# A change to a kernel

A Trainium2 kernel in raw Bass. Each change is traced through the code before it is run; then its result is given, and at the end why.

## The inputs

From the reference program:

~~~python
kernel_name = 'mk_gnn_preln_d4_gnn_r32_5ce2f7'
~~~

The reference program's inputs, by name, type and shape:

~~~text
x: float32 [50000, 256]
src: int32 [50000]
dst: int32 [50000]
edge_attr_2: float32 [50000, 2]
edge_weight: float32 [50000]
L0_gnn_W: float32 [256, 256]
L0_gnn_b: float32 [256]
L0_gnn_mag_w: float32 [1, 256]
L0_gnn_mag_b: float32 [1]
L0_gnn_attn_w: float32 [1, 512]
L1_gnn_w_nbr: float32 [256, 256]
L1_gnn_w_own: float32 [256, 256]
L1_gnn_bias: float32 [256]
L2_gnn_W_s: float32 [256, 256]
L2_gnn_W_t: float32 [256, 256]
L2_gnn_W_attn: float32 [1, 256]
L2_gnn_W_fc: float32 [256, 256]
L2_gnn_b_fc: float32 [256]
L3_gnn_W_forward: float32 [64, 256]
L3_gnn_W_reverse: float32 [64, 256]
L3_gnn_attn_forward: float32 [1, 4, 64]
~~~

## The kernel

This version passes the check below. Parts that the changes do not touch are left out, as marked.

~~~python
from contextlib import ExitStack
import concourse.bass as bass
from concourse import mybir
ALU = mybir.AluOpType
ACT = mybir.ActivationFunctionType
AX = mybir.AxisListType
F32 = mybir.dt.float32
BF16 = mybir.dt.bfloat16
I32 = mybir.dt.int32
P = 128
U = 8
R = 16
BANKS = 8
D = 256
# ... lines 15 to 18 left out
    def sb(self, name, shape, dt=F32):
        return self.ctx.enter_context(self.nc.sbuf_tensor(f"{self.name}_{name}", shape, dt))
    def ps(self, name, shape, dt=F32):
        return self.ctx.enter_context(self.nc.psum_tensor(f"{self.name}_{name}", shape, dt))
    def sem(self, name):
        self.sems.append(self.nc.alloc_semaphore(f"{self.name}_{name}"))
        return self.sems[-1]
    def sem_per_slot(self, name, n=U):
        return [self.sem(f"{name}{j}") for j in range(n)]
# ... lines 28 to 31 left out
def peeled(engine, count, body):
    body(0, True)
    if count > 1:
        with engine.Fori(1, count) as i:
            body(i, False)
class Chain:
    def __init__(self, engine, sem):
        self.engine, self.sem, self.n = engine, sem, 0
# ... lines 40 to 43 left out
def columns(t, c, n=1):
    return t[:, bass.ds(c, n)]
def constants(nc, k):
    ph = Phase(nc, "const")
    ramp_i = ph.sb("ramp_i", [P, k.TC], I32)
    filled, s_done = ph.sem("filled"), ph.sem("done")
    with nc.Block() as block:
        @block.gpsimd
        def _(pool):
            nc.gpsimd.memset(k.ones[:], 1.0).then_inc(filled, 1)
            nc.gpsimd.iota(ramp_i[:], pattern=[[1, k.TC]], base=0, channel_multiplier=0).then_inc(filled, 1)
            pool.wait_ge(filled, 2)
            nc.gpsimd.affine_select(out=k.ident[:], in_=k.ones[:], compare_op=ALU.is_equal, fill=0.0, base=0,
                                    pattern=[[-1, P]], channel_multiplier=1).then_inc(s_done, 1)
            nc.gpsimd.affine_select(out=k.before[:], in_=k.ones[:], compare_op=ALU.is_gt, fill=0.0, base=0,
                                    pattern=[[1, P]], channel_multiplier=-1).then_inc(s_done, 1)
        @block.vector
        def _(dve):
            nc.vector.memset(k.pos_i[:], 0).then_inc(s_done, 1)
            dve.wait_ge(filled, 2)
            nc.vector.tensor_copy(k.ramp[:], ramp_i[:]).then_inc(s_done, 1)
            dve.wait_ge(s_done, 4)
            nc.vector.tensor_copy(k.ident_bf[:], k.ident[:]).then_inc(s_done, 1)
    ph.close()
def load_edges(nc, k, a, rows):
    ph = Phase(nc, "load")
    E, TC, B = k.E, k.TC, k.TC // P
# ... lines 71 to 80 left out
    preset, landed, cast, turn, s_done = (ph.sem(n) for n in ("preset", "landed", "cast", "turn", "done"))
    step, summed, rows_made, rows_put = (ph.sem(n) for n in ("step", "summed", "rows_made", "rows_put"))
# ... lines 83 to 98 left out
        def _(pool):
            nc.gpsimd.iota(prev_i[:], pattern=[[P * P, B]], base=-1, channel_multiplier=P).then_inc(preset, 1)
            for t in raw_i:
                nc.gpsimd.iota(t[:], pattern=[[P * P, B], [1, P]], base=0, channel_multiplier=P).then_inc(preset, 1)
# ... lines 103 to 144 left out
        def _(pe):
            pe.wait_ge(cast, 4)
            pe.wait_ge(landed, n_landed)
            for n, t in enumerate([raw[0], raw[1], raw[2], part[0], part[1]]):
                for b in range(B):
                    ins = nc.tensor.transpose(turned[n][:, b * P:(b + 1) * P], t[:, b, :], k.ident[:])
                ins.then_inc(turn, 1)
            pe.wait_ge(step, 4)
            nc.tensor.matmul(p_falls[0:1, 0:1], most[:], k.ones[:, 0:1], start=True, stop=True).then_inc(summed, 1)
    ph.close()
def rank_phase(nc, k, name, key, payload, width, target, only_if):
    ph = Phase(nc, name)
    NI, NT, NTH = k.NT // U, k.NT, k.NT
# ... lines 158 to 176 left out
    turned, copied, same, masked = ph.sem("turned"), ph.sem("copied"), ph.sem("same"), ph.sem("masked")
    ranked, added, advanced, picked_n = ph.sem("ranked"), ph.sem("added"), ph.sem("advanced"), ph.sem("picked_n")
    index_ready, row_ready, turn_pool = ph.sem("index_ready"), ph.sem("row_ready"), ph.sem("turn_pool")
# ... lines 180 to 322 left out
def rank_sources(nc, k, pos_out, ends, score):
    ph = Phase(nc, "rank_src")
    NT, NTH, BLOCKS, FOUR, TWO = k.NT, k.NT, k.NT // U, 4, 2 * U
# ... lines 326 to 336 left out
    take_src, take_dst = ph.sb("take_src", [P, TWO], I32), ph.sb("take_dst", [P, TWO], I32)
    of_src, of_dst = ph.sb("of_src", [P, TWO, 2]), ph.sb("of_dst", [P, TWO, 2])
# ... lines 339 to 344 left out
    turned, copied_b, copied, same, masked = (ph.sem(n) for n in ("turned", "copied_b", "copied", "same", "masked"))
    ranked, added, snapped, picked_n, rank_kept = (ph.sem(n) for n in ("ranked", "added", "snapped", "picked_n", "rank_kept"))
    indexed, scored, turn_pool = ph.sem("indexed"), ph.sem("scored"), ph.sem("turn_pool")
    got = ph.sem_per_slot("got", 2)
# ... lines 349 to 366 left out
    with nc.Block() as block:
# ... lines 368 to 417 left out
        def _(pe):
# ... lines 419 to 433 left out
            def turn(t, j):
                after(pe, copied, t - 1)
                nc.tensor.transpose(p_turn[j % 2][:, 0:P],
                                    at_low[:, bass.ds(t, 1), :].rearrange("p o f -> p (o f)"), k.ident_bf[:]).then_inc(turned, 1)
# ... lines 438 to 442 left out
            def rank(t, j):
                pe.wait_ge(copied, t + 1)
# ... lines 445 to 453 left out
        def _(act):
            act.wait_ge(prefix, 1)
            def snap(t, j):
                after(act, added, t)
                after(act, ranked, t - FOUR + 1)
                nc.scalar.copy(starts[j % FOUR][:], p_run[:, 0:NTH]).then_inc(snapped, 1)
            def copies(t, j):
                act.wait_ge(turned, t + 1)
                after(act, same, t - FOUR + 1)
                nc.scalar.copy(low_tb[j % FOUR][:], p_turn[j % 2][:, 0:P]).then_inc(copied_b, 1)
                after(act, ranked, t - U + 1)
                nc.scalar.copy(low_t[j][:], p_turn[j % 2][:, 0:P]).then_inc(copied, 1)
# ... lines 466 to 502 stand in the diff
    B = whole.shape[1]
    fields = keys.shape[1]
    got = ph.sb("got", [P, B, width, fields])
    key = got[:, :, :, field]
    prev, nxt = ph.sb("prev", [P, B]), ph.sb("next", [P, B])
    preset, landed, s_done = ph.sem("preset"), ph.sem("landed"), ph.sem("done")
    table = keys.rearrange("(r w) c -> r w c", w=width)
# ... lines 510 to 513 left out
    with nc.Block() as block:
        @block.sync
        def _(sp):
            sp.wait_ge(preset, 3)
            for b in range(B):
                r, n = b * P, min(P, rows - b * P)
                sp.dma_start(got[0:n, b, :, :].rearrange("r w c -> r (w c)"),
                             table[r:r + n, :, :].rearrange("r w c -> r (w c)")).then_inc(landed, 16)
# ... lines 522 to 543 left out
def segment_reduce(nc, k, name, val, same_prev, same_next, whole, op, out):
    ph = Phase(nc, name)
    B, W = whole.shape[1], val.shape[2]
    most = op == "max"
    none = -FAR if most else 0.0
    step, join = (ALU.add, ALU.max) if most else (ALU.mult, ALU.add)
    go_f, go_b, go_w = ph.sb("go_f", [P, B, W]), ph.sb("go_b", [P, B, W]), ph.sb("go_w", [P, B])
    fwd, bwd = ph.sb("fwd", [P, B, W]), ph.sb("bwd", [P, B, W])
    ends = ph.sb("ends", [P, 6, B])
# ... lines 553 to 558 left out
    step_done, ends_out, rows_in = ph.sem("step"), ph.sem("ends_out"), ph.sem("rows_in")
# ... lines 560 to 614 left out
def sorted_edges(nc, k, sorted_rows, dst_keys):
    ph = Phase(nc, "sorted")
    B, NT = k.TC // P, k.NT
    got = ph.sb("got", [P, B, P, 5])
    field = [{1: k.dst_row, 2: k.weight_row}[n] if n in (1, 2) else ph.sb(f"field{n}", [P, B, P]) for n in range(5)]
    turned = [ph.ps(f"turned{n}", [P, B * P]) for n in range(5)]
    preset, landed, split, turn, s_done, kept = (ph.sem(n) for n in ("preset", "landed", "split", "turn", "done", "kept"))
# ... lines 622 to 636 left out
        def _(dve):
            nc.vector.memset(got[:], 0.0).then_inc(preset, 1)
            dve.wait_ge(landed, 16 * B)
            for n in range(5):
                nc.vector.tensor_copy(field[n][:], got[:, :, :, n]).then_inc(split, 1)
            for n in range(5):
                dve.wait_ge(turn, n + 1)
                nc.vector.tensor_copy(k.fields[:, :, n], turned[n][:]).then_inc(s_done, 1)
        @block.tensor
        def _(pe):
            for n in range(5):
                pe.wait_ge(split, n + 1)
                for b in range(B):
                    ins = nc.tensor.transpose(turned[n][:, b * P:(b + 1) * P], field[n][:, b, :], k.ident[:])
                ins.then_inc(turn, 1)
    ph.close()
def edge_columns(nc, k):
    ph = Phase(nc, "columns")
    step = ph.sem("step")
    with nc.Block() as block:
        @block.vector
        def _(dve):
            chain = Chain(dve, step)
            chain(nc.vector.tensor_copy(k.src_i[:], k.fields[:, :, 0]))
            chain(nc.vector.tensor_copy(k.dst_i[:], k.fields[:, :, 1]))
# ... lines 662 to 666 left out
        self.engine, self.sem, self.base, self.n, self.each = engine, sem, turn * each, 0, each
# ... lines 668 to 672 left out
    def end(self):
        assert self.n == self.each, (self.n, self.each)
def group_rows(table, base, n=ROWS):
# ... lines 676 to 679 left out
S = 4
# ... lines 681 to 684 left out
        self.last = H - S + 1
        self.first, self.final = (isinstance(H, int) and H == at for at in (0, groups - 1))
# ... lines 687 to 690 left out
def pipeline(engine, groups, stages, apart=0, by_tile=False):
# ... lines 692 to 716 left out
def tile_rows(table, base, n=G):
    return table[bass.ds(base, n * P), :].rearrange("(g p) f -> p g f", p=P)
def plan(nc, k, dst_row, tables):
    ph = Phase(nc, "plan")
    NT, B, K = k.NT, k.TC // P, k.K
    HALF = (K + 1) // 2
# ... lines 723 to 729 left out
    ends, ends_i = ph.sb("ends", [1, NT]), ph.sb("ends_i", [1, NT], I32)
# ... lines 731 to 737 left out
    counted, landed, step, passed_n, rowed, flushed_n, noded, hot, spread_n, kept = (ph.sem(n) for n in (
        "counted", "landed", "step", "passed", "rowed", "flushed", "noded", "hot", "spread", "kept"))
# ... lines 740 to 742 left out
        def _(pool):
            nc.gpsimd.iota(wide_i[:], pattern=[[1, 2 * HALF]], base=0, channel_multiplier=0).then_inc(counted, 1)
            nc.gpsimd.iota(tile_i[:], pattern=[[P, B]], base=0, channel_multiplier=1).then_inc(counted, 1)
        @block.sync
        def _(sp):
            sp.dma_start(ends[:], k.dst_keys.rearrange("(o n w) -> o n w", o=1, w=P)[:, :, P - 1],
                         allow_slow_non_contiguous=True).then_inc(landed, 16)
            sp.wait_ge(kept, 1)
            for table, rows in zip(tables, (places[:].rearrange("o n c -> o (n c)"), needs[:].rearrange("o n c -> o (n c)"),
                                            flush_at[:], free_at[:])):
                sp.dma_start(table, rows).then_inc(landed, 16)
            sp.wait_ge(landed, 16 * 5)
# ... lines 755 to 831 left out
    ph = Phase(nc, name)
    B, HALF = k.TC // P, (k.K + 1) // 2
# ... lines 834 to 836 left out
    counted, cast, hot, spread_n, s_done = (ph.sem(n) for n in ("counted", "cast", "hot", "spread", "done"))
    with nc.Block() as block:
        @block.gpsimd
        def _(pool):
            nc.gpsimd.iota(tile_i[:], pattern=[[P, B]], base=0, channel_multiplier=1).then_inc(counted, 1)
        @block.vector
        def _(dve):
            dve.wait_ge(counted, 1)
            nc.vector.tensor_copy(tile[:], tile_i[:]).then_inc(cast, 1)
            dve.wait_ge(cast, 1)
            for b in range(B):
                nc.vector.tensor_scalar(onehot[b][:], k.edge_tile[:], tile[:, b:b + 1], None, ALU.is_equal).then_inc(hot, 1)
            for n in range(2):
                dve.wait_ge(spread_n, n + 1)
                nc.vector.tensor_copy(out[:, n * HALF:(n + 1) * HALF], p_out[n][:, 0:HALF]).then_inc(s_done, 1)
        @block.tensor
        def _(pe):
            pe.wait_ge(hot, B)
            for n in range(2):
                for b in range(B):
                    ins = nc.tensor.matmul(p_out[n][:, 0:HALF], rows[:, b, :], onehot[b][:, n * HALF:(n + 1) * HALF],
                                           start=b == 0, stop=b == B - 1)
                ins.then_inc(spread_n, 1)
    ph.close()
def merge(nc, k, name, base, out, table=None, weight=None, heads=None):
    ph = Phase(nc, name)
    NT, K, NI, LAG = k.NT, k.K, k.NT // U, 4
# ... lines 864 to 867 left out
    take_i = ph.sb("take_i", [P, R], I32)
# ... lines 869 to 873 left out
    planned, opened, seeded, masked, clear, steps, kept, rows_ready, indexed, turn_pool, turn_sp = (ph.sem(n) for n in (
# ... lines 875 to 884 left out
    def in_steps(engine, body, n=U):
# ... lines 886 to 889 left out
    with nc.Block() as block:
# ... lines 891 to 919 left out
        def _(pe):
# ... lines 921 to 924 left out
            def go(i, first, n):
                at = addresses(pe, places, i * (2 * U), 2 * n)
# ... lines 927 to 935 left out
        def _(act):
            def hold(q):
# ... lines 938 to 945 left out
            at = []
            def flush(q):
# ... lines 948 to 969 left out
                if not (isinstance(q.H, int) and q.H + 2 + S >= groups):
                    act.wait_ge(seeded, G * q.H + 3 * G)
                    hold(Group(q.H + 2 + S, (q.h + 2) % S, None, groups))
            for n in range(S):
                hold(Group(n, n, 0, groups))
# ... lines 975 to 979 left out
            for n in range(2):
                hold(Group(S + n, n, 1, groups))
            act.wait_ge(planned, 64)
            pipeline(act, groups, [(0, flush)], apart=S + 2)
            for h in range(S):
# ... lines 985 to 995 stand in the diff
                if heads is not None:
                    message, power = heads
                    for n in range(LAG):
                        nc.gpsimd.tensor_tensor(
                            rows[:, (j + n) * D:(j + n + 1) * D].rearrange("p (h f) -> p h f", h=4),
                            message(t + n).rearrange("p (o f) -> p o f", o=1).to_broadcast([P, 4, 64]),
                            power(t + n).rearrange("p (h o) -> p h o", o=1).to_broadcast([P, 4, 64]), ALU.mult
                        ).then_inc(rows_ready, 1)
                    return
                pool.wait_ge(indexed, c + 1)
                pool.sem_inc(turn_pool, 1)
                for n in range(LAG):
                    nc.gpsimd.indirect_dma_start(rows[:, (j + n) * D:(j + n + 1) * D], None, table,
                                                 bass.IndirectOffsetOnAxis(take_i[:, j + n:j + n + 1], 0)
                                                 ).then_inc(row_in[j // LAG], 16)
                if j:
                    pool.wait_ge(row_in[j // LAG - 1], 16 * LAG * (i + 1))
                    pool.sem_inc(rows_ready, LAG)
                elif not first:
                    pool.wait_ge(row_in[R // LAG - 1], 16 * LAG * i)
                    pool.sem_inc(rows_ready, LAG)
            def tiles(i, first, n=R):
                for j in range(0, n, LAG):
                    block(i * (R // LAG) + j // LAG, i, j, first)
# ... lines 1020 to 1029 left out
def shares_by_edge(nc, k, shares, table, out):
    ph = Phase(nc, "share_in")
    NI, HALF, RING = k.NT // U, U // 2, 4
    TURNED = NI // 2
    GATHERED = NI - TURNED
    START = GATHERED * U
    take_i, got = ph.sb("take_i", [P, 2, U], I32), ph.sb("got", [P, 2, U])
# ... lines 1037 to 1045 left out
    indexed, copied, turn_pool, digits, low_hot, high_hot, turned, low_copied, rowed, picked_n, kept = (ph.sem(n) for n in (
        "indexed", "copied", "turn_pool", "digits", "low_hot", "high_hot", "turned", "low_copied", "rowed", "picked", "kept"))
    got_in = ph.sem_per_slot("got_in", 2)
    def walk(engine, stages):
# ... lines 1050 to 1058 left out
        with engine.Fori(1, TURNED) as i:
# ... lines 1060 to 1062 left out
            tile(TURNED, j)
    def later(engine, sem, count):
        if not isinstance(count, int) or count > 0:
            engine.wait_ge(sem, count)
# ... lines 1067 to 1098 stand in the diff
            chain(nc.vector.tensor_scalar(part_i[:], k.pos_i[:], 7, None, ALU.logical_shift_right))
            chain(nc.vector.tensor_copy(high[:], part_i[:]))
            chain(nc.vector.tensor_scalar(part_i[:], k.pos_i[:], P - 1, None, ALU.bitwise_and))
            chain(nc.vector.tensor_copy(low[:], part_i[:]))
            def hots(t, j):
                later(dve, turned, t - RING + 1)
                nc.vector.tensor_scalar(at_low[j % RING][:], k.ramp[:, 0:P], columns(low, t + START), None, ALU.is_equal
                                        ).then_inc(low_hot, 1)
                later(dve, picked_n, t - RING + 1)
                nc.vector.tensor_scalar(at_high[j % RING][:], k.ramp[:, 0:k.NT], columns(high, t + START), None, ALU.is_equal
                                        ).then_inc(high_hot, 1)
            def pick(t, j):
# ... lines 1111 to 1113 left out
                nc.vector.tensor_tensor_reduce(junk[:], at_high[j % RING][:], p_row[j % RING][:, 0:k.NT], 1.0, 0.0,
                                               ALU.mult, ALU.add, picked[:, j:j + 1]).then_inc(picked_n, 1)
                if j == U - 1:
                    dve.wait_ge(picked_n, t + 1)
                    nc.vector.tensor_copy(columns(out, t + START - U + 1, U), picked[:]).then_inc(kept, 1)
# ... lines 1119 to 1133 left out
        def _(act):
            def copies(t, j):
                act.wait_ge(turned, t + 1)
                later(act, rowed, t - RING + 1)
                nc.scalar.copy(low_t[j % RING][:], p_turn[j % 2][:, 0:P]).then_inc(low_copied, 1)
            walk(act, [(0, copies)])
    ph.close()
def node_pass(nc, k, layer, x_in, mixed_in=None, tables=()):
    ph = Phase(nc, f"node{layer}")
# ... lines 1143 to 1149 left out
    if layer == 1:
        xc, mixed = both("xc", [P, G, D]), both("mixed", [P, G, D])
        small = [[ph.sb(f"small{h}_{n}", [P, G]) for n in range(12)] for h in range(S)]
        half = ph.sb("half", [P, G])
# ... lines 1154 to 1180 left out
    product, out_made, gated, scale_made, raw_made, clamped, turn_pool, turn_sp, inverted, bias_in, stats_in = (
        ph.sem(n) for n in ("product", "out_made", "gated", "scale_made", "raw_made", "clamped", "turn_pool", "turn_sp",
                            "inverted", "bias_in", "stats_in"))
# ... lines 1184 to 1516 left out
def score_sources(nc, k, table_src, table_dst, out, turned_in, h_out):
    ph = Phase(nc, "score2")
    NT, LAG, HOT = k.NT, 4, 4
    a, b = ([ph.sb(f"{n}{j}", [P, D]) for j in range(R)] for n in "ab")
    take_a, take_b = ph.sb("take_a", [P, R], I32), ph.sb("take_b", [P, R], I32)
# ... lines 1522 to 1528 left out
    p_table = ph.ps("table", [P, 512])
# ... lines 1530 to 1534 left out
    h_got, h_put = ph.sem_per_slot("h_got", S), ph.sem_per_slot("h_put", S)
    indexed, turn_pool, digits, added, bent, scored, low_hot, high_hot, placed, s_done = (ph.sem(n) for n in (
        "indexed", "turn_pool", "digits", "added", "bent", "scored", "low_hot", "high_hot", "placed", "done"))
    got = ph.sem_per_slot("got", R // LAG)
    def in_tiles(engine, body):
        body(0, True, R)
        with engine.Fori(1, NT // R) as i:
            body(i, False, R)
        if NT % R:
            body(NT // R, False, NT % R)
# ... lines 1545 to 1558 stand in the diff
                        nc.gpsimd.indirect_dma_start(a[m][:], None, table_src,
                                                     bass.IndirectOffsetOnAxis(take_a[:, m:m + 1], 0)).then_inc(got[j // LAG], 16)
                        nc.gpsimd.indirect_dma_start(b[m][:], None, table_dst,
                                                     bass.IndirectOffsetOnAxis(take_b[:, m:m + 1], 0)).then_inc(got[j // LAG], 16)
            in_tiles(pool, tiles)
        @block.vector
        def _(dve):
# ... lines 1566 to 1570 left out
            def place(t, j, first):
                dve.wait_ge(scored, t + 1)
                if not (first and j < HOT):
                    dve.wait_ge(placed, t - HOT + 1)
                nc.vector.tensor_scalar(at_high[j % HOT][:], k.ramp[:, 0:NT], columns(high, t), score[:, j:j + 1],
                                        ALU.is_equal, ALU.mult).then_inc(high_hot, 1)
            def tiles(i, first, n):
                for j in range(n):
                    t = i * R + j
                    z0, z1 = z[2 * (j % 2)], z[2 * (j % 2) + 1]
                    if j % LAG == 0:
                        dve.wait_ge(got[j // LAG], 16 * 2 * LAG * (i + 1))
                    if not (first and j < 2):
                        dve.wait_ge(bent, t - 1)
                    nc.vector.tensor_tensor(z0[:], a[j][:], b[j][:], ALU.add).then_inc(added, 1)
# ... lines 1586 to 1605 left out
        def _(pe):
            def tiles(i, first, n):
# ... lines 1608 to 1624 left out
        def _(act):
            def tiles(i, first, n):
                for j in range(n):
                    side, g = j // G, j % G
                    if g == 0 and not first:
                        act.wait_ge(h_put[side], 16 * i)
                    act.wait_ge(product, i * R + j + 1)
                    nc.scalar.copy(h[side][:, g, :], p_h[g][:, 0:D]).then_inc(h_made, 1)
            in_tiles(act, tiles)
        @block.sync
        def _(sp):
# ... lines 1636 to 1639 left out
            def store(q):
                sp.wait_ge(h_made, G * q.H + G)
                sp.dma_start(group_rows(h_out, q.H * ROWS), h[q.h][:]).then_inc(h_put[q.h], 16)
            pipeline(sp, groups, [(0, load), (3, store)], apart=2)
# ... lines 1644 to 1706 stand in the diff
    p = ph.ps("p", [P, k.TC])
    turned, s_done = ph.sem("turned"), ph.sem("done")
    with nc.Block() as block:
        @block.tensor
        def _(pe):
            for b in range(k.TC // P):
                ins = nc.tensor.transpose(p[:, b * P:(b + 1) * P], cols[:, b * P:(b + 1) * P], k.ident[:])
            ins.then_inc(turned, 1)
        @block.vector
        def _(dve):
            dve.wait_ge(turned, 1)
            nc.vector.tensor_copy(rows[:].rearrange("p b q -> p (b q)"), p[:]).then_inc(s_done, 1)
    ph.close()
def powers(nc, k, name, rows, most, power):
    ph = Phase(nc, name)
# ... lines 1722 to 1725 left out
        def _(dve):
            nc.vector.tensor_tensor(less[:], rows[:], most[:], ALU.subtract).then_inc(lessened, 1)
        @block.scalar
        def _(act):
            act.wait_ge(lessened, 1)
            nc.scalar.activation(power[:], less[:], ACT.Exp).then_inc(raised, 1)
    ph.close()
def divide(nc, k, name, power, total, share):
    ph = Phase(nc, name)
    below, inverse = ph.sb("below", [P, k.TC // P, P]), ph.sb("inverse", [P, k.TC // P, P])
    step = ph.sem("step")
    with nc.Block() as block:
        @block.vector
        def _(dve):
            chain = Chain(dve, step)
            chain(nc.vector.tensor_scalar(below[:], total[:], 1e-10, None, ALU.add))
            chain(nc.vector.reciprocal(inverse[:], below[:]))
            chain(nc.vector.tensor_tensor(share[:], power[:], inverse[:], ALU.mult))
    ph.close()
def shares_by_source(nc, k, cols, shares, table):
    hold = Phase(nc, "by_src")
    B, NT = k.TC // P, k.NT
# ... lines 1748 to 1755 left out
    ph = Phase(nc, "src_out")
    step, stored, turned, s_done = (ph.sem(n) for n in ("step", "stored", "turned", "done"))
# ... lines 1758 to 1760 left out
        def _(dve):
            chain = Chain(dve, step)
            chain(nc.vector.reciprocal(inverse[:], total[:]))
            chain(nc.vector.tensor_tensor(share[:], power[:], inverse[:], ALU.mult))
            dve.wait_ge(turned, 1)
            nc.vector.tensor_copy(table[:], p[:]).then_inc(s_done, 1)
        @block.tensor
        def _(pe):
            pe.wait_ge(step, 2)
            for b in range(B):
                ins = nc.tensor.transpose(p[:, b * P:(b + 1) * P], share[:, b, :], k.ident[:])
            ins.then_inc(turned, 1)
        @block.sync
        def _(sp):
            sp.wait_ge(step, 2)
            for b in range(B):
                n = min(P, NT - b * P)
                sp.dma_start(shares[b * P * P:(b * P + n) * P, :].rearrange("(a p) o -> a (p o)", p=P),
                             share[0:n, b, :]).then_inc(stored, 16)
            sp.wait_ge(stored, 16 * B)
    ph.close()
    hold.close()
def head_powers(nc, k, scores):
    ph = Phase(nc, "head_pow")
    NT = k.NT
# ... lines 1786 to 1789 left out
    counted, step, reduced, raised = (ph.sem(n) for n in ("counted", "step", "reduced", "raised"))
    with nc.Block() as block:
        @block.gpsimd
        def _(pool):
            nc.gpsimd.iota(place_i[:], pattern=[[P, NT]], base=0, channel_multiplier=1).then_inc(counted, 1)
            pool.wait_ge(step, 4)
            nc.gpsimd.partition_all_reduce(all_most[:], most[:], P, bass.bass_isa.ReduceOp.max).then_inc(reduced, 1)
# ... lines 1797 to 1809 left out
        def _(act):
            act.wait_ge(step, 5)
            nc.scalar.activation(scores[:], less[:], ACT.Exp).then_inc(raised, 1)
    ph.close()
def head_shares(nc, k, powers):
    hold = Phase(nc, "heads")
    B, NT = k.TC // P, k.NT
    rows = [hold.sb(f"rows{n}", [P, B, P]) for n in range(4)]
    total = [hold.sb(f"total{n}", [P, B, P]) for n in range(4)]
    ph = Phase(nc, "head_rows")
    cols = [ph.sb(f"cols{n}", [P, k.TC]) for n in range(4)]
    p = [ph.ps(f"p{n}", [P, k.TC]) for n in range(4)]
    cleared, split, turned, s_done = (ph.sem(n) for n in ("cleared", "split", "turned", "done"))
    with nc.Block() as block:
        @block.vector
        def _(dve):
            for n in range(4):
                nc.vector.memset(cols[n][:, NT:k.TC], 0.0).then_inc(cleared, 1)
                nc.vector.tensor_copy(cols[n][:, 0:NT], powers[:, :, n]).then_inc(split, 1)
            for n in range(4):
                dve.wait_ge(turned, n + 1)
                nc.vector.tensor_copy(rows[n][:].rearrange("p b q -> p (b q)"), p[n][:]).then_inc(s_done, 1)
        @block.tensor
        def _(pe):
            for n in range(4):
                pe.wait_ge(cleared, n + 1)
                pe.wait_ge(split, n + 1)
                for b in range(B):
                    ins = nc.tensor.transpose(p[n][:, b * P:(b + 1) * P], cols[n][:, b * P:(b + 1) * P], k.ident[:])
                ins.then_inc(turned, 1)
# ... lines 1840 to 1842 left out
    ph = Phase(nc, "head_cols")
    below, inverse, share = ([ph.sb(f"{m}{n}", [P, B, P]) for n in range(4)] for m in ("below", "inverse", "share"))
    p = [ph.ps(f"p{n}", [P, k.TC]) for n in range(4)]
    step, shared, turned, s_done = (ph.sem(n) for n in ("step", "shared", "turned", "done"))
    with nc.Block() as block:
        @block.vector
        def _(dve):
            chain = Chain(dve, step)
            for n in range(4):
                chain(nc.vector.tensor_scalar(below[n][:], total[n][:], 1e-10, None, ALU.add))
                chain(nc.vector.reciprocal(inverse[n][:], below[n][:]))
                nc.vector.tensor_tensor(share[n][:], rows[n][:], inverse[n][:], ALU.mult).then_inc(shared, 1)
            for n in range(4):
                dve.wait_ge(turned, n + 1)
                nc.vector.tensor_copy(powers[:, :, n], p[n][:, 0:NT]).then_inc(s_done, 1)
        @block.tensor
        def _(pe):
            for n in range(4):
                pe.wait_ge(shared, n + 1)
                for b in range(B):
                    ins = nc.tensor.transpose(p[n][:, b * P:(b + 1) * P], share[n][:, b, :], k.ident[:])
                ins.then_inc(turned, 1)
    ph.close()
    hold.close()
def weights(nc, k, a):
    ph = Phase(nc, "weights")
# ... lines 1869 to 1876 left out
    p_flat = ph.ps("p_flat", [P, 512])
    p_attn = ph.ps("p_attn", [P, 512])
    landed, turned, s_done = ph.sem("landed"), ph.sem("turned"), ph.sem("done")
# ... lines 1880 to 1893 left out
    with nc.Block() as block:
        @block.sync
        def _(sp):
            for to, frm in loads + thin:
                sp.dma_start(to, frm, allow_slow_non_contiguous=True).then_inc(landed, 16)
        @block.tensor
        def _(pe):
# ... lines 1901 to 1910 left out
            for c in range(2):
# ... lines 1912 to 1914 left out
                for n in range(2):
                    nc.tensor.matmul(p_attn[:, 8 + (c * 2 + n) * 4:12 + (c * 2 + n) * 4], flat[n][:, c * P:(c + 1) * P],
                                     attn3[:], start=True, stop=True)
            pe.wait_ge(spread_out, 2)
            for d in range(2):
                ins = nc.tensor.matmul(p_attn[:, 4:6], bias_rows[:, d, :], attn0[:, d, :], start=d == 0, stop=d == 1)
            ins.then_inc(turned, 1)
        @block.vector
        def _(dve):
            dve.wait_ge(landed, 16 * len(loads + thin))
            nc.vector.tensor_tensor(k.both_bias[:], k.own_bias[:], k.fc_bias[:], ALU.add).then_inc(s_done, 1)
            for d in range(2):
                nc.vector.tensor_scalar(bias_rows[:, d, :], k.ones[:], bias0[:, d:d + 1], None, ALU.mult).then_inc(spread_out, 1)
            dve.wait_ge(turned, 1)
# ... lines 1929 to 1937 stand in the diff
    pass
def gnn_kernel(nc, a, out, check=None):
    k = Kept()
    k.N, k.E = a["x"].shape[0], a["src"].shape[0]
    k.NT = -(-max(k.N, k.E) // (P * U)) * U
# ... lines 1943 to 1948 left out
    with ExitStack() as ctx:
        def sb(name, shape, dt=F32):
            return ctx.enter_context(nc.sbuf_tensor(name, shape, dt))
        k.ones, k.ident, k.before = sb("ones", [P, P]), sb("ident", [P, P]), sb("before", [P, P])
# ... lines 1953 to 1955 left out
        k.fields = sb("fields", [P, k.TC, 5])
        k.src_i, k.dst_i, k.pos_i = (sb(n, [P, k.TC], I32) for n in ("src_i", "dst_i", "pos_i"))
# ... lines 1958 to 1965 left out
        k.w2, k.w3 = early("w2", [P, 2, 3 * D]), early("w3", [P, 2, P + 8])
# ... lines 1967 to 1971 left out
        k.src_sorted, shares = dram("src_sorted", (k.NP, 1)), dram("shares", (k.NP, 1))
# ... lines 1973 to 1975 left out
        h1, from_src, to_dst, h2, h3 = (dram(n, (k.NP, w)) for n, w in
# ... lines 1977 to 1990 left out
        hold = Phase(nc, "soft0")
# ... lines 1992 to 1997 left out
            def _(dve):
                nc.vector.memset(score[:], 0.0).then_inc(zero, 1)
# ... lines 2000 to 2009 left out
        hold = Phase(nc, "soft1")
# ... lines 2011 to 2015 left out
        hold = Phase(nc, "soft2")
# ... lines 2017 to 2019 left out
        zero = hold.sem("zero")
        with nc.Block() as block:
            @block.vector
            def _(dve):
                nc.vector.memset(share[:], 0.0).then_inc(zero, 1)
                nc.vector.memset(by_place[:], 0.0).then_inc(zero, 1)
        score_sources(nc, k, from_src, to_dst, by_place, turned2, h2)
        shares_by_source(nc, k, by_place, shares, by_place)
        shares_by_edge(nc, k, shares, by_place, share)
        to_rows(nc, k, "rows2", share, rows)
        by_step(nc, k, "steps2", rows, at_step)
        merge(nc, k, "merge2", own2, x3, table=h2, weight=at_step)
        hold.close()
# ... lines 2033 to 2044 stand in the diff
        "L0_gnn_attn_w", "L1_gnn_w_nbr", "L1_gnn_w_own", "L1_gnn_bias", "L2_gnn_W_s", "L2_gnn_W_t", "L2_gnn_W_attn",
        "L2_gnn_W_fc", "L2_gnn_b_fc", "L3_gnn_W_forward", "L3_gnn_W_reverse", "L3_gnn_attn_forward"]
def kernel(**inputs):
    import numpy as np
# ... lines 2049 to 2060 left out
~~~

## The check

Each version is built for the chip and then run in the instruction-level simulator with its race detector on. The run must end, and the outputs must be finite and agree with the reference within bounds. A version can fail by a data race, a semaphore race, a deadlock, NaN or inf, wrong values, a read of memory that it has not written, or a refusal by the build. The simulator fills memory that was never written with NaN and refuses most reads of bytes that still belong to an earlier tile.

## Change 1, to the kernel above

~~~diff
--- before.py
+++ after.py
@@ -466,37 +466,43 @@
             walk(act, [(2, snap), (0, copies)])
         @block.gpsimd
         def _(pool):
-            def block_of(i, half, uses):
+            def index(i, half):
                 at = half * U
                 nc.gpsimd.tensor_copy(take_src[:, at:at + U], columns(k.src_i, i * U, U)).then_inc(indexed, 1)
                 nc.gpsimd.tensor_copy(take_dst[:, at:at + U], columns(k.dst_i, i * U, U)).then_inc(indexed, 1)
-                pool.wait_ge(indexed, 2 * (i + 1))
-                pool.sem_inc(turn_pool, 1)
-                for j in range(at, at + U):
-                    nc.gpsimd.indirect_dma_start(of_src[:, j, :], None, ends,
-                                                 bass.IndirectOffsetOnAxis(take_src[:, j:j + 1], 0)).then_inc(got[half], 16)
-                    nc.gpsimd.indirect_dma_start(of_dst[:, j, :], None, ends,
-                                                 bass.IndirectOffsetOnAxis(take_dst[:, j:j + 1], 0)).then_inc(got[half], 16)
             def join(i, half, uses):
                 at = half * U
                 pool.wait_ge(got[half], 16 * 2 * U * uses)
                 nc.gpsimd.tensor_tensor(columns(score, i * U, U), of_src[:, at:at + U, 0], of_dst[:, at:at + U, 1],
                                         ALU.add).then_inc(scored, 1)
-                pool.wait_ge(scored, i + 1)
+            def block_of(i, half, uses, late):
+                at = half * U
+                pool.wait_ge(indexed, 2 * (i + 1))
                 pool.sem_inc(turn_pool, 1)
-            block_of(0, 0, 1)
-            block_of(1, 1, 1)
-            join(0, 0, 1)
+                if late is not None:
+                    pool.wait_ge(scored, i)
+                    pool.sem_inc(turn_pool, 1)
+                for j in range(at, at + U):
+                    nc.gpsimd.indirect_dma_start(of_src[:, j, :], None, ends,
+                                                 bass.IndirectOffsetOnAxis(take_src[:, j:j + 1], 0)).then_inc(got[half], 16)
+                if late is not None:
+                    join(i - 1, 1 - half, late)
+                index(i + 1, 1 - half)
+                for j in range(at, at + U):
+                    nc.gpsimd.indirect_dma_start(of_dst[:, j, :], None, ends,
+                                                 bass.IndirectOffsetOnAxis(take_dst[:, j:j + 1], 0)).then_inc(got[half], 16)
+            index(0, 0)
+            block_of(0, 0, 1, None)
+            pool.sem_inc(scored, 1)
+            block_of(1, 1, 1, 1)
             with pool.Fori(1, BLOCKS // 2) as i:
-                block_of(2 * i, 0, i + 1)
-                join(2 * i - 1, 1, i)
-                block_of(2 * i + 1, 1, i + 1)
-                join(2 * i, 0, i + 1)
+                block_of(2 * i, 0, i + 1, i)
+                block_of(2 * i + 1, 1, i + 1, i + 1)
             if BLOCKS % 2:
-                block_of(BLOCKS - 1, 0, BLOCKS // 2 + 1)
-            join(2 * (BLOCKS // 2) - 1, 1, BLOCKS // 2)
-            if BLOCKS % 2:
+                block_of(BLOCKS - 1, 0, BLOCKS // 2 + 1, BLOCKS // 2)
                 join(BLOCKS - 1, 0, BLOCKS // 2 + 1)
+            else:
+                join(BLOCKS - 1, 1, BLOCKS // 2)
     ph.close()
 def segments(nc, k, name, keys, rows, width, same_prev, same_next, whole, field=0):
     ph = Phase(nc, name)
@@ -985,11 +991,15 @@
                 act.wait_ge(put[h], 16 * (uses_of(h, groups) + (out.shape[0] % P > 0 and h == (groups - 1) % S)))
         @block.gpsimd
         def _(pool):
+            def index(t, slot):
+                nc.gpsimd.tensor_copy(take_i[:, slot:slot + LAG], columns(k.src_i, t, LAG)).then_inc(indexed, 1)
+            if table is not None:
+                index(0, 0)
             pool.wait_ge(planned, 64)
             def block(c, i, j, first):
                 t = i * R + j
                 if table is not None:
-                    nc.gpsimd.tensor_copy(take_i[:, j:j + LAG], columns(k.src_i, t, LAG)).then_inc(indexed, 1)
+                    index(t + LAG, (j + LAG) % R)
                 if not first:
                     pool.wait_ge(steps, counts(pool, free_at, t + LAG - 1 - R, 1)[0])
                     pool.sem_inc(turn_pool, 1)
@@ -1067,32 +1077,37 @@
     with nc.Block() as block:
         @block.gpsimd
         def _(pool):
-            def gathers(i, half, uses):
+            def index(i, half):
                 nc.gpsimd.tensor_copy(take_i[:, half, :], columns(k.pos_i, i * U, U)).then_inc(indexed, 1)
-                pool.wait_ge(indexed, i + 1)
-                pool.sem_inc(turn_pool, 1)
-                for j in range(U):
-                    nc.gpsimd.indirect_dma_start(got[:, half, j:j + 1], None, shares,
-                                                 bass.IndirectOffsetOnAxis(take_i[:, half, j:j + 1], 0)).then_inc(got_in[half], 16)
             def keep(i, half, uses):
                 pool.wait_ge(got_in[half], 16 * U * uses)
                 pool.sem_inc(turn_pool, 1)
                 nc.gpsimd.tensor_copy(columns(out, i * U, U), got[:, half, :]).then_inc(copied, 1)
-                pool.wait_ge(copied, i + 1)
+            def gathers(i, half, late):
+                pool.wait_ge(indexed, i + 1)
                 pool.sem_inc(turn_pool, 1)
-            gathers(0, 0, 1)
+                if late is not None:
+                    pool.wait_ge(copied, i)
+                    pool.sem_inc(turn_pool, 1)
+                for j in range(U):
+                    if j == HALF:
+                        if late is not None:
+                            keep(i - 1, 1 - half, late)
+                        index(i + 1, 1 - half)
+                    nc.gpsimd.indirect_dma_start(got[:, half, j:j + 1], None, shares,
+                                                 bass.IndirectOffsetOnAxis(take_i[:, half, j:j + 1], 0)).then_inc(got_in[half], 16)
+            index(0, 0)
+            gathers(0, 0, None)
+            pool.sem_inc(copied, 1)
             gathers(1, 1, 1)
-            keep(0, 0, 1)
             with pool.Fori(1, GATHERED // 2) as i:
-                gathers(2 * i, 0, i + 1)
-                keep(2 * i - 1, 1, i)
+                gathers(2 * i, 0, i)
                 gathers(2 * i + 1, 1, i + 1)
-                keep(2 * i, 0, i + 1)
             if GATHERED % 2:
-                gathers(GATHERED - 1, 0, GATHERED // 2 + 1)
-            keep(2 * (GATHERED // 2) - 1, 1, GATHERED // 2)
-            if GATHERED % 2:
+                gathers(GATHERED - 1, 0, GATHERED // 2)
                 keep(GATHERED - 1, 0, GATHERED // 2 + 1)
+            else:
+                keep(GATHERED - 1, 1, GATHERED // 2)
         @block.vector
         def _(dve):
             chain = Chain(dve, digits)
@@ -1545,14 +1560,23 @@
     with nc.Block() as block:
         @block.gpsimd
         def _(pool):
+            def index(t, slot):
+                nc.gpsimd.tensor_copy(take_a[:, slot:slot + LAG], columns(k.src_i, t, LAG)).then_inc(indexed, 1)
+                nc.gpsimd.tensor_copy(take_b[:, slot:slot + LAG], columns(k.dst_i, t, LAG)).then_inc(indexed, 1)
+            index(0, 0)
             def tiles(i, first, n):
                 for j in range(0, n, LAG):
                     t = i * R + j
+                    if j + LAG == R:
+                        pool.wait_ge(got[0], 16 * 2 * LAG * (i + 1))
+                        pool.sem_inc(turn_pool, 1)
+                    elif not first:
+                        pool.wait_ge(got[j // LAG + 1], 16 * 2 * LAG * i)
+                        pool.sem_inc(turn_pool, 1)
+                    index(t + LAG, (j + LAG) % R)
                     if not first:
                         pool.wait_ge(added, t + LAG - R)
                         pool.sem_inc(turn_pool, 1)
-                    nc.gpsimd.tensor_copy(take_a[:, j:j + LAG], columns(k.src_i, t, LAG)).then_inc(indexed, 1)
-                    nc.gpsimd.tensor_copy(take_b[:, j:j + LAG], columns(k.dst_i, t, LAG)).then_inc(indexed, 1)
                     pool.wait_ge(indexed, 2 * (i * (R // LAG) + j // LAG + 1))
                     pool.sem_inc(turn_pool, 1)
                     for m in range(j, j + LAG):
@@ -1644,63 +1668,65 @@
             for side in range(S):
                 sp.wait_ge(h_put[side], 16 * uses_of(side, groups))
     ph.close()
-def score_pass(nc, k, name, table, out, messages):
-    ph = Phase(nc, name)
-    NI, LAG, W = k.NT // U, 4, 136
-    a = [ph.sb(f"a{j}", [P, W]) for j in range(U)]
-    take_a = ph.sb("take_a", [P, U], I32)
-    z = [ph.sb(f"z{n}", [P, D]) for n in range(4)]
-    indexed, turn_pool, scored, step = (ph.sem(n) for n in ("indexed", "turn_pool", "scored", "step"))
-    got_a = ph.sem_per_slot("got_a")
-    with nc.Block() as block:
-        @block.scalar
-        def _(act):
-            def index(t, j, late):
-                if late is not None:
-                    act.wait_ge(got_a[j], 16 * late)
-                nc.scalar.copy(take_a[:, j:j + 1], columns(k.src_i, t)).then_inc(indexed, 1)
-            for j in range(LAG):
-                index(j, j, None)
-            def tiles(i, first):
-                for j in range(U):
-                    t = i * U + j
-                    if j < U - LAG:
-                        index(t + LAG, j + LAG, None if first else i)
-                    else:
-                        index(t + LAG, j + LAG - U, i + 1)
-            peeled(act, NI, tiles)
+def score_messages(nc, k, table, messages, out):
+    ph = Phase(nc, "score3")
+    NT, LAG, W = k.NT, 4, 68
+    a = [ph.sb(f"a{j}", [P, 2 * W]) for j in range(R)]
+    take_a = ph.sb("take_a", [P, R], I32)
+    z = [ph.sb(f"z{n}", [P, W]) for n in range(LAG)]
+    indexed, turn_pool, scaled, scored, s_done = (ph.sem(n) for n in ("indexed", "turn_pool", "scaled", "scored", "done"))
+    got = ph.sem_per_slot("got", R // LAG)
+    def in_tiles(engine, body):
+        body(0, True, R)
+        with engine.Fori(1, NT // R) as i:
+            body(i, False, R)
+        if NT % R:
+            body(NT // R, False, NT % R)
+    with nc.Block() as block:
         @block.gpsimd
         def _(pool):
-            def tiles(i, first):
-                for j in range(U):
-                    t = i * U + j
-                    pool.wait_ge(indexed, t + 1)
+            def index(t, slot):
+                nc.gpsimd.tensor_copy(take_a[:, slot:slot + LAG], columns(k.src_i, t, LAG)).then_inc(indexed, 1)
+            index(0, 0)
+            def tiles(i, first, n):
+                for j in range(0, n, LAG):
+                    t = i * R + j
+                    if j + LAG == R:
+                        pool.wait_ge(got[0], 16 * LAG * (i + 1))
+                        pool.sem_inc(turn_pool, 1)
+                    elif not first:
+                        pool.wait_ge(got[j // LAG + 1], 16 * LAG * i)
+                        pool.sem_inc(turn_pool, 1)
+                    index(t + LAG, (j + LAG) % R)
+                    if not first:
+                        pool.wait_ge(scored, t + LAG - R)
+                        pool.sem_inc(turn_pool, 1)
+                    pool.wait_ge(indexed, i * (R // LAG) + j // LAG + 1)
                     pool.sem_inc(turn_pool, 1)
-                    if not first:
-                        pool.wait_ge(scored, t - U + 1)
-                        pool.sem_inc(turn_pool, 1)
-                    nc.gpsimd.indirect_dma_start(a[j][:], None, table,
-                                                 bass.IndirectOffsetOnAxis(take_a[:, j:j + 1], 0)).then_inc(got_a[j], 16)
-            peeled(pool, NI, tiles)
-        @block.vector
-        def _(dve):
-            def tiles(i, first):
-                for j in range(U):
-                    t = i * U + j
-                    dve.wait_ge(got_a[j], 16 * (i + 1))
-                    s = Steps(dve, step, t, 3)
-                    z0, z1 = z[2 * (j % 2)], z[2 * (j % 2) + 1]
-                    fwd, rev = k.fields[:, bass.ds(t, 1), 3], k.fields[:, bass.ds(t, 1), 4]
-                    nc.vector.tensor_scalar(z0[:, 0:64], a[j][:, 64:128], rev, None, ALU.mult)
-                    s(nc.vector.tensor_scalar(z0[:, 64:68], a[j][:, 132:136], rev, None, ALU.mult))
-                    nc.vector.scalar_tensor_tensor(messages[:, bass.ds(t, 1), 0:64].rearrange("p o f -> p (o f)"),
-                                                   a[j][:, 0:64], fwd, z0[:, 0:64], ALU.mult, ALU.add)
-                    s(nc.vector.scalar_tensor_tensor(z1[:, 0:4], a[j][:, 128:132], fwd, z0[:, 64:68], ALU.mult, ALU.add))
-                    s(nc.vector.scalar_tensor_tensor(out[:, bass.ds(t, 1), :].rearrange("p o f -> p (o f)"),
-                                                     z1[:, 0:4], 0.2, z1[:, 0:4], ALU.mult, ALU.max))
-                    dve.sem_inc(scored, 1)
-                    s.end()
-            peeled(dve, NI, tiles)
+                    for m in range(j, j + LAG):
+                        nc.gpsimd.indirect_dma_start(a[m][:], None, table,
+                                                     bass.IndirectOffsetOnAxis(take_a[:, m:m + 1], 0)).then_inc(got[j // LAG], 16)
+            in_tiles(pool, tiles)
+        @block.vector
+        def _(dve):
+            def tiles(i, first, n):
+                for j in range(0, n, LAG):
+                    t = i * R + j
+                    dve.wait_ge(got[j // LAG], 16 * LAG * (i + 1))
+                    if not (first and j == 0):
+                        dve.wait_ge(scored, t)
+                    for m in range(LAG):
+                        nc.vector.tensor_scalar(z[m][:], a[j + m][:, W:2 * W], k.fields[:, bass.ds(t + m, 1), 4], None, ALU.mult
+                                                ).then_inc(scaled, 1)
+                    for m in range(LAG):
+                        dve.wait_ge(scaled, t + m + 1)
+                        nc.vector.scalar_tensor_tensor(messages[:, bass.ds(t + m, 1), :].rearrange("p o f -> p (o f)"),
+                                                       a[j + m][:, 0:W], k.fields[:, bass.ds(t + m, 1), 3], z[m][:],
+                                                       ALU.mult, ALU.add).then_inc(scored, 1)
+            in_tiles(dve, tiles)
+            dve.wait_ge(scored, NT)
+            nc.vector.scalar_tensor_tensor(out[:], messages[:, :, 64:W], 0.2, messages[:, :, 64:W], ALU.mult, ALU.max
+                                           ).then_inc(s_done, 1)
     ph.close()
 def to_rows(nc, k, name, cols, rows):
     ph = Phase(nc, name)
@@ -1929,9 +1955,10 @@
             to = [k.w0[:, :, 0:D], k.w2[:, :, 0:D], k.w2[:, :, D:2 * D], k.w2[:, :, 2 * D:3 * D]]
             for n in range(4):
                 nc.vector.tensor_copy(to[n], p_turn[n][:].rearrange("p (c o) -> p c o", c=2)).then_inc(s_done, 1)
-            nc.vector.tensor_copy(k.w3[:, :, 0:P], p_flat[:, 0:2 * P].rearrange("p (c o) -> p c o", c=2)).then_inc(s_done, 1)
+            ways = k.w3[:].rearrange("p c (n o) -> p c n o", n=2)
+            nc.vector.tensor_copy(ways[:, :, :, 0:64], p_flat[:, 0:2 * P].rearrange("p (c n o) -> p c n o", c=2, n=2)).then_inc(s_done, 1)
             nc.vector.tensor_copy(k.w0[:, :, D + 1:D + 3], p_attn[:, 0:4].rearrange("p (c o) -> p c o", c=2)).then_inc(s_done, 1)
-            nc.vector.tensor_copy(k.w3[:, :, P:P + 8], p_attn[:, 8:24].rearrange("p (c o) -> p c o", c=2)).then_inc(s_done, 1)
+            nc.vector.tensor_copy(ways[:, :, :, 64:68], p_attn[:, 8:24].rearrange("p (c n o) -> p c n o", c=2, n=2)).then_inc(s_done, 1)
             nc.vector.tensor_copy(k.bias0[:, D + 1:D + 3], p_attn[:, 4:6]).then_inc(s_done, 1)
     ph.close()
 class Kept:
@@ -2033,12 +2060,12 @@
         node_pass(nc, k, 3, x3, tables=(h3,))
         until_heads.close()
         hold = Phase(nc, "soft3")
-        messages, head_scores = hold.sb("messages", [P, k.NT, 64]), hold.sb("head_scores", [P, k.NT, 4])
-        score_pass(nc, k, "score3", h3, head_scores, messages)
+        messages, head_scores = hold.sb("messages", [P, k.NT, 68]), hold.sb("head_scores", [P, k.NT, 4])
+        score_messages(nc, k, h3, messages, head_scores)
         head_powers(nc, k, head_scores)
         head_shares(nc, k, head_scores)
         merge(nc, k, "merge3", x3, out, heads=(
-            lambda t: messages[:, bass.ds(t, 1), :].rearrange("p o f -> p (o f)"),
+            lambda t: messages[:, bass.ds(t, 1), 0:64].rearrange("p o f -> p (o f)"),
             lambda t: head_scores[:, bass.ds(t, 1), :].rearrange("p o f -> p (o f)")))
         hold.close()
 _INS = ["x", "src", "dst", "edge_attr_2", "edge_weight", "L0_gnn_W", "L0_gnn_b", "L0_gnn_mag_w", "L0_gnn_mag_b",
~~~

### Trace

1. Hunks in order.
   - rank_sources, pool: `block_of`/`join` are split into `index`, `join`, `block_of`; touches `take_src`, `take_dst`, `of_src`, `of_dst`, `indexed`, `got[0..1]`, `scored`, `turn_pool`, with one bare `pool.sem_inc(scored, 1)`.
   - merge, pool: the index copy moves one block ahead; touches `take_i`, `indexed`.
   - shares_by_edge, pool: same split; touches `take_i`, `got`, `got_in`, `indexed`, `copied`.
   - score_sources, pool: index copy one block ahead behind new waits on `got`.
   - score_pass is replaced by score_messages: `a` (16 of 136 columns), `z` (4 of 68), `take_a`, `scaled`, `scored`, `got`, `messages`, `out`.
   - weights: column layout of `k.w3`.
   - caller: `messages` 64 to 68 columns; merge3 reads `0:64`.

2. rank_sources counts. `index(0, 0)` brings `indexed` to 2, and block 0 waits `2 * (i + 1)` = 2. Inside block 0, `index(1, 1)` brings it to 4; block 1 waits 4. At block i the copies issued so far are index 0..i, exactly 2(i+1), so no later copy can satisfy the wait early.
   `scored`: the bare increment makes 1, and block 1's `wait_ge(scored, 1)` comes before any join is issued. join(0) sits inside block 1 and makes 2; block 2 waits 2. At block i the sum is 1 + (i-1) joins = i, all of which are needed. The wait is met by one set of increments only.

3. Does block i overwrite `of_src[half]` while join(i-2) reads it? The wait `scored >= i` includes join(i-2), and it precedes both gather sets. Block 4 (half 0) waits 4 = bare 1 + joins 0, 1, 2; join(2) read half 0. Closed.

4. Does `index(i + 1, 1 - half)` overwrite indices that block i-1's descriptors still read? It follows `join(i - 1, 1 - half, late)`, whose `pool.wait_ge(got[half], 16 * 2 * U * uses)` is 256 per use. Block 1: late 1, got[0] >= 256. Block 2 (loop i=1): late 1, got[1] >= 256. Block 3: late 2, got[0] >= 512. The Trainium skill's DMA page says the full increment means all data landed, and the next increments on that semaphore come from a later block. In block 0 half 1 is untouched. Odd end: block BLOCKS-1 has late BLOCKS//2, then `join(BLOCKS - 1, 0, BLOCKS // 2 + 1)`; even end joins half 1 with BLOCKS//2 uses. Both counts match.

5. The last index reads columns BLOCKS*U = NT up to NT+8 of `k.src_i`. Is that inside [P, TC] and written? `B = k.TC // P` makes TC a multiple of 128 as used, NT is a multiple of 8, and head_shares does `nc.vector.memset(cols[n][:, NT:k.TC], 0.0)`, which presumes NT < TC; hence TC >= NT+8. The definition of TC is left out. `edge_columns` copies `k.fields[:, :, 0]` whole into `k.src_i` (and field 1 into `k.dst_i`), and sorted_edges fills `k.fields[:, :, n]` for all B*P columns. Those bytes are written, and no gather uses the last indices.

6. The final join no longer has a wait on itself. Is `score` safe for the following phase? `constants` likewise ends with a copy into `ident_bf` that only increments `s_done`, nothing waiting there, and later phases read it; the ordering comes from the end of `nc.Block()` and `ph.close()`. What those emit is not printed, but the removed wait was not the only kind of phase end in use; to_rows ends without one too.

7. merge. `index(0, 0)` gives `indexed` 1; block c issues one more copy and then waits `c + 1`. Block 0 waits 1 while two copies are issued. Pool's queue is in order per core, and an instruction completes only when all eight cores have done so, hence the first increment belongs to the first copy.
   WAR on `take_i`: block c writes the four columns of block c+1, last used by block c-3. Block 3 (j=12) writes columns 0..3; block 1 waited `row_in[0]` >= 64 after its gathers. Middle: i=1, j=0 writes 4..7, used by block 1; block 2 (j=8) waited `row_in[1]` >= 64. i=1, j=4 writes 8..11 of block 2, waited in block 3. i=1, j=8 writes 12..15 of block 3; i=1, j=0 waited `row_in[3]` >= 64. Every slot is free. With heads, `table` is None in merge3 and neither index is emitted. The last read is NT..NT+4, inside by step 5.

8. shares_by_edge. `indexed` is i+1 at gathers(i). `copied` is bare 1 plus keeps 0..i-2 = i, so the write to `got[:, half]` follows keep(i-2). At j == 4, keep(i-1) waits 128 * late: gathers(1,1,1) has got_in[0] >= 128; loop i=1 has gathers(2,0,1) on got_in[1] >= 128 and gathers(3,1,2) on got_in[0] >= 256. Then `index` overwrites a half whose gathers have landed. The last index reads GATHERED*U, below NT plus 8, and `k.pos_i` was memset whole. For odd GATHERED the closing keep uses G//2+1; for even, G//2. Closed by the keep wait.

9. score_sources. index(0,0): `indexed` 2. Trip 0: j=0 writes columns 4..7, waits 2; j=4 and j=8 follow, unused slots. j=12: `got[0]` >= 128, then columns 0..3. Trip 1: j=0 waits got[1] >= 128, j=4 got[2] >= 128, j=8 got[3] >= 128, j=12 got[0] >= 256. Each is the exact preceding use of the slot being written. Could this wait deadlock with DVE? The awaited gathers are already issued and need nothing further. A tail of 8 tiles runs j=0, 4 with got[1] and got[2], both used in the preceding full trip.

10. score_messages, pool side, has the same pattern at 64 per use: trip 1, j=0 waits got[1] >= 64. `indexed` wait is 4i + j/4 + 1, matching one copy per block. Refill of `a[j..j+3]` waits `scored >= t + 4 - 16`: at t=16, four tiles scored.

11. DVE side. At t=4: `wait_ge(scored, 4)` frees z[0..3]; four products into z, `scaled` 5..8; each sum waits `scaled >= t + m + 1` before reading z[m]. The VectorE page says program order alone does not make such a read safe, and this wait supplies it. `scored` of tile m implies that its product also read `a`, since the sum waited on it. After the loops `wait_ge(scored, NT)` covers every write of `messages`; tails contribute 8 tiles, so the total reaches NT. All SBUF inputs start at partition 0, and scalars are [P,1] fp32.

12. Layout. Old table: forward 0:64, reverse 64:128, attention 128:132 and 132:136. New `ways` puts way n at 68n, with 0:64 from `p_flat` (c n o) and 64:68 from `p_attn[:, 8:24]`, where the matmul wrote 8 + (c*2+n)*4, also (c n o). Thus `a[:, 0:68]` is forward message plus score, `W:2 * W` reverse. Sum = fwd*A + rev*B for both, then max(0.2s, s) once over [P, NT, 4], same as before. node_pass's use of `k.w3` for layer 3 is left out; the total width stays 136. No `s_done` count changes in weights.

13. Space: `a` gains 8*544 = 4352 B, `z` falls from 4096 to 1088, `take_a` gains 32, and `messages` gains 16 B per tile. Growth is small and the total cannot be formed.

14. All counts close. The riskiest access is `index(i + 1, 1 - half)` over live index columns, closed by `pool.wait_ge(got[half], 16 * 2 * U * uses)` in the join before it; the read beyond NT is next, resting on NT < TC. The forecast is a pass.

Verdict before the run: it passes the check (chance of passing: 86 in 100).

### Result

The version passed the check. It also gave the right result on a Trainium2 chip.

## Why change 1 passed

A near version failed with a data race:

~~~text
RaceCondition: Single-core race (core 0)
WRITE(score2_take_a) without proper synchronization with prior op READ(score2_take_a) that updates score2_got0 to 16, but this WRITE only waited on score2_got0 >= 0 since its last clear or decrement (9732 increments before that are not counted).
Prior Instruction I-14721 :  PL DMACopy out=[dt.float32@score2_a0_set:[[256, 128], [1, 256]]] in=[dt.float32@from_src_set:[[256, 50176], [1, 256]], dt.int32@score2_take_a_set:[[16, 128], [1, 1]], R[Pool_last_index_14719]] queue=qPoolDynamic mode=Copy oob_is_err=True cce_op=AluOpType.bypass single_packet=False ant_dge_precooked=False  update:S[score2_got0]+=16
[cut]
~~~

From that version to this one:

~~~diff
--- before.py
+++ after.py
@@ -1568,4 +1568,10 @@
                 for j in range(0, n, LAG):
                     t = i * R + j
+                    if j + LAG == R:
+                        pool.wait_ge(got[0], 16 * 2 * LAG * (i + 1))
+                        pool.sem_inc(turn_pool, 1)
+                    elif not first:
+                        pool.wait_ge(got[j // LAG + 1], 16 * 2 * LAG * i)
+                        pool.sem_inc(turn_pool, 1)
                     index(t + LAG, (j + LAG) % R)
                     if not first:
@@ -1686,4 +1692,10 @@
                 for j in range(0, n, LAG):
                     t = i * R + j
+                    if j + LAG == R:
+                        pool.wait_ge(got[0], 16 * LAG * (i + 1))
+                        pool.sem_inc(turn_pool, 1)
+                    elif not first:
+                        pool.wait_ge(got[j // LAG + 1], 16 * LAG * i)
+                        pool.sem_inc(turn_pool, 1)
                     index(t + LAG, (j + LAG) % R)
                     if not first:
~~~

The riskiest access is `index(t + LAG, (j + LAG) % R)` in score_sources and score_messages. It now overwrites index columns one block ahead, while the gathers that last used those columns may still be reading them.

What keeps it right is the new wait on the semaphore of exactly those gathers: `got[0]` at `16 * 2 * LAG * (i + 1)` when `j + LAG == R`, otherwise, after the first trip, `got[j // LAG + 1]` at `16 * 2 * LAG * i`. At i=0, j=12 this is `got[0]` >= 128, all eight gathers of block 0, before columns 0..3 are rewritten. score_messages has the same form with 64 per use.

The near version lacks only these two sets of lines. Its message names a write of `score2_take_a` against the earlier DMACopy, which reads `score2_take_a` and raises `score2_got0`, with a wait on `score2_got0` of only >= 0. The DVE's wait on `got` and the Pool's wait on `added` do not help. In the first trip, where j=12 rewrites columns 0..3, the Pool does not wait on `added` at all. Later the index copy stands before `pool.wait_ge(added, t + LAG - R)`, and that count reaches only the last use of slots j..j+3, one block short of the columns that the copy writes.

The rule is in the message, and the DMA page supports it: only the full increment shows that a DMA has finished. score_messages without its lines was not shown failing; the same race there is likely.

The trace in hindsight. The forecast was right. Step 9 decided it: the waits on `got` cover the exact preceding use of each slot; step 10 repeats this for score_messages at 64 per use. Recounted, 128 and 64 per use hold, as do the `indexed`, `scored` and `copied` sums in steps 2, 7 and 8.

Step 14 named the index copy of rank_sources as the riskiest access, while the near version failed at the one that step 9 closes. Step 5 rested on the left-out definition of `TC`, step 6 on the unprinted phase end, and step 12 on the left-out use of `k.w3` in node_pass. The result settles these for the inputs run: no out-of-bounds read, no race at the phase ends and the right values in the simulator, and the right result on the chip.

To carry over. When an index copy for indirect gathers is moved ahead into a ring, check that a wait on the full completion count of the gathers that last read that slot stands before the copy, not merely before the next gathers.
